# A change to a kernel

A Trainium2 kernel in Tile for eight cores. Each change is traced through the code before it is run; then its result is given, and at the end why.

## The inputs

From the reference program:

~~~python
kernel_name = 'mk_flamingo_gated_d1_seqx_r4_d6f9ee'
~~~

The reference program's inputs, by name, type and shape, before any split over the cores:

~~~text
x: bfloat16 [16, 100, 512]
ctx_512: bfloat16 [16, 361, 128]
g_xattn: bfloat16 [1]
g_ffn: bfloat16 [1]
L0_xattn_Wq: bfloat16 [512, 512]
L0_xattn_Wkv_expand: bfloat16 [1024, 128]
L0_xattn_Wout: bfloat16 [512, 512]
L0_ffn_router_w: bfloat16 [512, 8]
L0_ffn_gate_w: bfloat16 [8, 512, 1024]
L0_ffn_up_w: bfloat16 [8, 512, 1024]
L0_ffn_down_w: bfloat16 [8, 1024, 512]
~~~

## The kernel

This version passes the check below.

~~~python
from contextlib import ExitStack
from concourse import bass, libnrt, mybir
from concourse.kernels.custom_comms.operand import get_peer_info
BF = mybir.dt.bfloat16
F32 = mybir.dt.float32
AF = mybir.ActivationFunctionType
ALU = mybir.AluOpType
AX = mybir.AxisListType
T = 100
H = 512
NH = 16
HD = 32
NE = 8
NI = 1024
C = 128
GROUPS = [list(range(8))]
NEG = -1.0e30
OFF = 200
A = 32
FW = 528
def input_shard_spec():
    all8 = ("core_a", "core_b", "hbm")
    return {
        "x": (all8, None, None),
        "ctx_512": (all8, None, None),
    }
def kernel(tc, ins, outs):
    with ExitStack() as st:
        emit(tc, st, ins, outs[0])
def emit(tc, st, ins, out):
    nc = tc.nc
    cst = st.enter_context(tc.sbuf_pool(name="cst", bufs=1))
    wk = st.enter_context(tc.sbuf_pool(name="wk", bufs=2))
    pp_ = st.enter_context(tc.psum_pool(name="ps", bufs=2))
    BUFS = {"tp": 2, "s": 2, "mm": 2, "pr": 2}
    def ps(shape, dt, tag):
        return pp_.tile(shape, dt, name=tag, tag=tag, bufs=BUFS[tag])
    def sb(shape, dt, name):
        return cst.tile(shape, dt, name=name)
    x, ctx = ins["x"], ins["ctx_512"]
    x_sb = sb([T, 2, H], BF, "x_sb")
    ctx_sb = sb([T, 2, 128], BF, "ctx_sb")
    wq_sb = [sb([128, 2, H], BF, f"wq_sb{i}") for i in range(2)]
    wkv_sb = sb([128, 8, 128], BF, "wkv_sb")
    wo_sb = sb([128, 4, H], BF, "wo_sb")
    rw_sb = sb([128, 4, NE], BF, "rw_sb")
    g_sb = sb([128, 2], BF, "g_sb")
    gw = sb([128, 4, NI], BF, "gw")
    uw = sb([128, 4, NI], BF, "uw")
    dw = sb([128, 8, H], BF, "dw")
    wq_v = ins["L0_xattn_Wq"][:, :].rearrange("(o p) f -> p o f", p=128)
    wkv_v = ins["L0_xattn_Wkv_expand"][:, :].rearrange("(h p o) f -> h p o f", h=2, p=128)
    nc.sync.dma_start(out=x_sb[:, 0, :], in_=x[0])
    nc.sync.dma_start(out=wkv_sb[:, 0:4], in_=wkv_v[0])
    nc.sync.dma_start(out=ctx_sb[:], in_=ctx[:, 0:T, :].rearrange("b p f -> p b f"))
    nc.sync.dma_start(out=wq_sb[0][:], in_=wq_v[:, 0:2])
    nc.sync.dma_start(out=x_sb[:, 1, :], in_=x[1])
    nc.sync.dma_start(out=wq_sb[1][:], in_=wq_v[:, 2:4])
    nc.sync.dma_start(out=wkv_sb[:, 4:8], in_=wkv_v[1])
    nc.sync.dma_start(out=rw_sb[:], in_=ins["L0_ffn_router_w"][:, :].rearrange("(o p) f -> p o f", p=128))
    nc.sync.dma_start(out=wo_sb[:], in_=ins["L0_xattn_Wout"][:, :].rearrange("(o p) f -> p o f", p=128))
    nc.sync.dma_start(out=g_sb[:, 0:1], in_=ins["g_xattn"][:].unsqueeze(0).broadcast_to([128, 1]))
    nc.sync.dma_start(out=g_sb[:, 1:2], in_=ins["g_ffn"][:].unsqueeze(0).broadcast_to([128, 1]))
    pid = nc.sync.partition_id()
    nc.sync.dma_start(out=gw[:], in_=ins["L0_ffn_gate_w"][bass.ds(pid, 1)].rearrange("e (o p) f -> p (e o) f", p=128))
    nc.sync.dma_start(out=uw[:], in_=ins["L0_ffn_up_w"][bass.ds(pid, 1)].rearrange("e (o p) f -> p (e o) f", p=128))
    nc.sync.dma_start(out=dw[:], in_=ins["L0_ffn_down_w"][bass.ds(pid, 1)].rearrange("e (o p) f -> p (e o) f", p=128))
    idn = sb([128, 128], BF, "idn")
    zw = sb([128, 256], BF, "zw")
    warm = sb([128, 1], F32, "warm")
    mask1 = sb([T, 4, T], BF, "mask1")
    k_bd = [sb([128, 4, 4, T], BF, f"k_bd{b}") for b in range(2)]
    xT = [sb([128, 4, T], BF, f"xT{b}") for b in range(2)]
    w2 = sb([128, 4, NE], BF, "w2")
    selB = sb([104, 4, T], BF, "selB")
    ltri = sb([128, 128], BF, "ltri")
    ones = sb([128, 128], BF, "ones")
    v_aug = sb([T, 2, NH, HD + 1], BF, "v_aug")
    mhalf = sb([T, 2], F32, "mhalf")
    rhsB = [[sb([104, T], BF, f"rhsB{b}{m}") for m in range(4)] for b in range(2)]
    pT = [sb([T, NH, 128], BF, f"pT{b}") for b in range(2)]
    iotaL = sb([T, 2, 8, 16], BF, "iotaL")
    iotaC = sb([128, C], BF, "iotaC")
    rank8 = sb([T, NE], F32, "rank8")
    tg = sb([128, 2], F32, "tg")
    xn = sb([T, 2, H], BF, "xn")
    xnT = sb([128, 4, 2, T], BF, "xnT")
    wqT = sb([128, 4, H], BF, "wqT")
    woT = sb([128, 4, H], BF, "woT")
    wkvT = sb([128, 8, 128], BF, "wkvT")
    ctxT = sb([128, 2, T], BF, "ctxT")
    qT = [sb([128, 4, T], BF, f"qT{b}") for b in range(2)]
    rwc = sb([128, 4, NE], BF, "rwc")
    x2 = sb([T, 2, H], F32, "x2")
    xn2 = sb([T, 2, H], BF, "xn2")
    oh = sb([T, 2, NE], BF, "oh")
    pg = sb([T, 2], F32, "pg")
    tx = [sb([128, 2, FW], BF, f"tx{b}") for b in range(2)]
    rx = [sb([128, 2, FW], BF, f"rx{b}") for b in range(2)]
    ty = [[sb([128, 2, 256], BF, f"ty{b}{u}") for u in range(2)] for b in range(2)]
    ry = [[sb([128, 2, 256], BF, f"ry{b}{u}") for u in range(2)] for b in range(2)]
    HALVES = [slice(0, T // 2), slice(T // 2, T)]
    PIECES = [[(u, slice(0, T)) for u in range(2)], [(u, r) for u in range(2) for r in HALVES]]
    fin = [[sb([T, 8, 256], BF, f"fin{b}{k}") for k in range(len(PIECES[b]))] for b in range(2)]
    selT = [sb([128, 2, T], BF, f"selT{b}") for b in range(2)]
    COMPUTE = (mybir.EngineType.PE, mybir.EngineType.Activation, mybir.EngineType.DVE, mybir.EngineType.Pool)
    st.enter_context(tc.manual_schedule(engines=set(COMPUTE)))
    def copy(eng, out, in_):
        if eng == "a":
            nc.scalar.copy(out, in_)
        elif eng == "v":
            nc.vector.tensor_copy(out, in_)
        else:
            nc.gpsimd.tensor_copy(out, in_)
    def dummies(t, n, cols=128):
        for _ in range(n):
            nc.tensor.matmul(t, lhsT=zw[:, 0:t.shape[0]], rhs=zw[:, 0:cols], start=True, stop=True, skip_group_check=True)
    def fill(n, tag):
        dummies(ps([128, 128], F32, tag)[:], n)
    def step(g, n=1):
        for _ in range(n):
            next(g)
    def run(*gens):
        gens = list(gens)
        while gens:
            for g in list(gens):
                if next(g, g) is g:
                    gens.remove(g)
    nc.gpsimd.memset(mask1[:], 0.0)
    nc.vector.memset(zw[:], 0.0)
    nc.vector.memset(idn[:], 0.0)
    nc.vector.memset(selB[:], 0.0)
    nc.vector.memset(k_bd[0][:], 0.0)
    nc.vector.memset(mhalf[:], -0.5)
    nc.vector.memset(ones[:], 1.0)
    nc.scalar.activation(warm[:], zw[:, 0:1], AF.Exp)
    nc.scalar.copy(k_bd[1][:].rearrange("p m j t -> p (m j t)"), zw[:, 0:1].broadcast_to([128, 16 * T]))
    nc.gpsimd.affine_select(out=idn[:], in_=idn[:], pattern=[[-1, 128]], compare_op=ALU.not_equal, fill=1.0, base=0, channel_multiplier=1)
    nc.gpsimd.affine_select(out=mask1[:], in_=mask1[:], pattern=[[0, 4], [-1, T]], compare_op=ALU.is_ge, fill=NEG, base=0, channel_multiplier=1)
    nc.gpsimd.affine_select(out=selB[:], in_=selB[:], pattern=[[0, 4], [-1, T]], compare_op=ALU.not_equal, fill=1.0, base=-4, channel_multiplier=1)
    nc.gpsimd.affine_select(out=selB[0:4], in_=selB[0:4], pattern=[[-1, 4], [0, T]], compare_op=ALU.not_equal, fill=1.0, base=0, channel_multiplier=1)
    def mask_rows(b, m):
        nc.gpsimd.memset(rhsB[b][m][:], 0.0)
        nc.gpsimd.affine_select(out=rhsB[b][m][:], in_=rhsB[b][m][:], pattern=[[1, T]], compare_op=ALU.is_ge, fill=NEG, base=4, channel_multiplier=-1)
    fill(18, "pr")
    nmr = [sb([T, 1], F32, f"nmr{b}") for b in range(2)]
    rs = [sb([T, 1], F32, f"rs{b}") for b in range(2)]
    mv = [sb([T, 2], F32, f"mv{b}") for b in range(2)]
    def stats(b, src):
        s_ = wk.tile([T, 6], F32, name="stats")
        nc.vector.bn_stats(s_[:], src)
        yield
        nc.vector.bn_aggr(mv[b][:], s_[:])
        yield
        nc.vector.tensor_scalar(rs[b][:], mv[b][:, 1:2], 1e-5, None, ALU.add)
        nc.gpsimd.tensor_tensor(rs[b][:], rs[b][:], mhalf[:, 0:1], ALU.pow)
        yield
    def norm_in(b, eng=nc.vector):
        eng.tensor_scalar(xn[:, b, :], x_sb[:, b, :], mv[b][:, 0:1], rs[b][:], ALU.subtract, ALU.mult)
    def norm_in_T(b, eng):
        tp = ps([128, 4, T], BF, "mm")
        for k in range(4):
            nc.tensor.transpose(tp[:, k, :], xn[:, b, k * 128:(k + 1) * 128], idn[0:T, 0:T])
        copy(eng, xnT[:, :, b, :], tp[:])
    def wT_steps(dst, src, o, eng, tag="tp"):
        tp = ps([128, 4, 128], BF, tag)
        for k in range(4):
            nc.tensor.transpose(tp[:, k, :], src[:, k * 128:(k + 1) * 128], idn[:])
        yield
        copy(eng, dst[:, :, o * 128:(o + 1) * 128], tp[:])
        yield
    def wT_group(*args):
        run(wT_steps(*args))
    def q_proj(b, plan):
        m = 0
        for size, eng in plan:
            pq = ps([128, size, T], F32, "mm")
            for i in range(size):
                for k in range(4):
                    nc.tensor.matmul(pq[:, i, :], lhsT=wqT[:, k, (m + i) * 128:(m + i + 1) * 128], rhs=xnT[:, k, b, :], start=(k == 0), stop=(k == 3))
            yield
            if eng == "a":
                nc.scalar.mul(qT[b][:, m:m + size], pq[:], HD ** -0.5)
            else:
                nc.vector.tensor_scalar(qT[b][:, m:m + size], pq[:], HD ** -0.5, None, ALU.mult)
            m += size
            yield
    def wkv_T(hf, eng, tag="tp"):
        tp = ps([128, 4, 128], BF, tag)
        for k in range(4):
            nc.tensor.transpose(tp[:, k, :], wkv_sb[:, hf * 4 + k, :], idn[:])
        copy(eng, wkvT[:, hf * 4:hf * 4 + 4].rearrange("l m r -> l (m r)").rearrange("l (p o) -> l o p", o=4), tp[:])
    def ctx_T(eng, tag="tp"):
        tp = ps([128, 2, T], BF, tag)
        for b in range(2):
            nc.tensor.transpose(tp[:, b, :], ctx_sb[:, b, :], idn[0:T, 0:T])
        copy(eng, ctxT[:], tp[:])
    def k_proj(b, m2, engs, tag):
        pk = ps([128, 2, T], F32, tag)
        for i in range(2):
            nc.tensor.matmul(pk[:, i, :], lhsT=wkvT[:, 2 * m2 + i, :], rhs=ctxT[:, b, :], start=True, stop=True)
        yield
        for j in range(4):
            copy(engs[j], k_bd[b][32 * j:32 * j + 32, 2 * m2:2 * m2 + 2, j], pk[32 * j:32 * j + 32])
            yield
    def x_T(b, eng):
        tp = ps([128, 4, T], BF, "tp")
        for k in range(4):
            nc.tensor.transpose(tp[:, k, :], x_sb[:, b, k * 128:(k + 1) * 128], idn[0:T, 0:T])
        copy(eng, xT[b][:], tp[:])
    vp = {}
    def v_mm(b, tag):
        vp[b] = ps([T, H], F32, tag)
        nc.tensor.matmul(vp[b][:], lhsT=ctxT[:, b, :], rhs=wkvT[:, 4:8, :].rearrange("p a b -> p (a b)"), start=True, stop=True)
    def v_copy(b, eng):
        copy(eng, v_aug[:, b, :, 0:HD], vp[b][:].rearrange("p (h d) -> p h d", d=HD))
    def router_constants():
        pm = ps([128, NE], F32, "tp")
        for k in range(4):
            nc.tensor.matmul(pm[:], lhsT=ones[:], rhs=rw_sb[:, k, :], start=(k == 0), stop=(k == 3))
        nc.vector.scalar_tensor_tensor(rwc[:], pm[:].unsqueeze(1).broadcast_to([128, 4, NE]), -1.0 / H, rw_sb[:], ALU.mult, ALU.add)
    def exchange(dst, src, ns, stream, **kw):
        with tc.collective(replica_groups=GROUPS, shared_outs=[dst], sems=1, stream=stream) as cc:
            (recv,) = cc.sems
            inc = cc.remote_dma_broadcast_einops(dst, src, remote_sem=recv, **kw)
            cc.wait_inc(recv, inc, acquire=[dst], expected_ns=ns)
    def to_rank0(b, src):
        with tc.collective(replica_groups=GROUPS, shared_outs=[t[:] for t in fin[b]], sems=len(fin[b]), stream="f") as cc:
            for arm in tc.SwitchCoreId([mybir.EngineType.Pool], n=256):
                me = arm.logical % 8
                first = arm.logical - me
                def physical(rank):
                    p = libnrt.logical_to_physical_core_id(first + rank, arm.node_id_4, trn_type="TRN2")
                    return type(arm.pa).from_phys(p, node_id=arm.node_id_4)
                peer = get_peer_info(arm.pa, physical(0))
                for k, (u, r) in enumerate(PIECES[b]):
                    cc.remote_dma(fin[b][k][r, me, :], src[u][r], remote_sem=cc.sems[k], pid=peer.peer_pid, routing_id=peer.peer_routing_id, dma_engine_mask=peer.peer_dma_mask)
                if me == 0:
                    n = sum(bin(get_peer_info(physical(r), physical(0)).peer_dma_mask).count("1") for r in range(8))
                    for k, (u, r) in enumerate(PIECES[b]):
                        cc.wait_inc(cc.sems[k], n, acquire=[fin[b][k][r]], expected_ns=2500)
    negm = [sb([T, NH], BF, f"negm{b}") for b in range(2)]
    o_sb = [sb([T, NH, HD], BF, f"o_sb{b}") for b in range(2)]
    oT = [sb([128, 4, T], BF, f"oT{b}") for b in range(2)]
    pr = [None, None]
    mx = [sb([T, 8], F32, f"mx{b}") for b in range(2)]
    sel = [sb([T, 2, 8, 16], BF, f"sel{b}") for b in range(2)]
    s1p = {}
    def s1_a(b, m, tag="s"):
        p = s1p[b, m] = ps([T, 4, T], F32, tag)
        nc.tensor.matmul(p[:], lhsT=idn[0:T, 0:T], rhs=mask1[:], start=True, stop=False, skip_group_check=True)
    def s1_b(b, m):
        nc.tensor.matmul(s1p[b, m][:], lhsT=qT[b][:, m, :], rhs=k_bd[b][:, m], start=False, stop=True, skip_group_check=True)
    def s1_mm(b, m, tag="s"):
        s1_a(b, m, tag)
        s1_b(b, m)
    def s1_max(b, m):
        nc.vector.tensor_reduce(negm[b][:, 4 * m:4 * m + 4], s1p[b, m][:], axis=AX.X, op=ALU.max, negate=True)
    def negT(b, m, eng):
        tp = ps([4, T], BF, "tp")
        nc.tensor.transpose(tp[:], negm[b][:, 4 * m:4 * m + 4], idn[0:T, 0:T])
        copy(eng, rhsB[b][m][0:4, :], tp[:])
    s2p = {}
    def s2_a(b, m, tag="pr"):
        p = s2p[b, m] = ps([T, 4, T], F32, tag)
        for j in range(4):
            nc.tensor.matmul(p[:, j, :], lhsT=k_bd[b][:, m, j, :], rhs=qT[b][:, m, :], start=(j == 0), stop=False, skip_group_check=True)
    def s2_b(b, m):
        p = s2p[b, m]
        for j in range(4):
            nc.tensor.matmul(p[:, j, :], lhsT=selB[:, j, :], rhs=rhsB[b][m][:], start=False, stop=(j == 3), skip_group_check=True)
        nc.scalar.activation(pT[b][:, 4 * m:4 * m + 4, 0:T], p[:], AF.Exp)
    po = {}
    def pv_mm(b, hf, tag, warmers=0):
        po[hf] = ps([128, 8, HD + 1], F32, tag)
        dummies(po[hf][:, 0:3, :].rearrange("p a b -> p (a b)"), warmers, 3 * HD + 3)
        for i in range(8):
            h = hf * 8 + i
            nc.tensor.matmul(po[hf][:, i, :], lhsT=pT[b][:, h, :], rhs=v_aug[:, b, h, :], start=True, stop=True)
    def pv_norm(b, hf):
        rc = wk.tile([T, 8, 1], F32, name="rc")
        nc.vector.reciprocal(rc[:], po[hf][0:T, :, HD:HD + 1])
        yield
        nc.vector.tensor_tensor(o_sb[b][:, hf * 8:hf * 8 + 8, :], po[hf][0:T, :, 0:HD], rc[:].broadcast_to([T, 8, HD]), ALU.mult)
        yield
    def o_T(b, hf, eng, tag="tp"):
        tp = ps([128, 2, T], BF, tag)
        of = o_sb[b][:].rearrange("p h d -> p (h d)")
        for k in range(2):
            c = (2 * hf + k) * 128
            nc.tensor.transpose(tp[:, k, :], of[:, c:c + 128], idn[0:T, 0:T])
        dst = oT[b][:, 2 * hf:2 * hf + 2, :]
        if eng == "a":
            nc.scalar.activation(dst, tp[:], AF.Copy, scale=tg[:, 0:1])
        else:
            nc.vector.tensor_scalar(dst, tp[:], tg[:, 0:1], None, ALU.mult)
    def o_res(b, tag, warmers=0):
        pr[b] = ps([T, H], F32, tag)
        dummies(pr[b][:, 0:128], warmers)
        nc.tensor.matmul(pr[b][:], lhsT=idn[0:T, 0:T], rhs=x_sb[:, b, :], start=True, stop=False)
    def o_proj(b, ks=range(4)):
        for k in ks:
            nc.tensor.matmul(pr[b][:], lhsT=oT[b][:, k, :], rhs=woT[:, k, :], start=False, stop=(k == 3))
    def stats2(b):
        yield from stats(b, pr[b][:])
        yield
        nc.vector.tensor_scalar(nmr[b][:], mv[b][:, 0:1], rs[b][:], -1.0, ALU.mult, ALU.mult)
    def router_W2():
        pw = ps([128, 4, NE], F32, "tp")
        for k in range(4):
            for o in range(4):
                nc.tensor.matmul(pw[:, k, :], lhsT=wo_sb[:, o, k * 128:(k + 1) * 128], rhs=rwc[:, o, :], start=(o == 0), stop=(o == 3))
        nc.vector.tensor_copy(w2[:], pw[:])
    lgs = [None, None]
    def router_mm(b, warmers=0):
        lg = ps([T, 128], F32, "tp")
        dummies(lg[:], warmers)
        lg = lgs[b] = lg[:, 0:NE]
        for k in range(4):
            nc.tensor.matmul(lg, lhsT=xT[b][:, k, :], rhs=rwc[:, k, :], start=(k == 0), stop=False)
        for k in range(4):
            nc.tensor.matmul(lg, lhsT=oT[b][:, k, :], rhs=w2[:, k, :], start=False, stop=(k == 3))
    def router(b):
        lg = lgs[b]
        nc.vector.max(mx[b][:], lg)
        yield
        cand = wk.tile([T, NE], F32, name="cand")
        nc.vector.scalar_tensor_tensor(cand[:], lg, mx[b][:, 0:1], rank8[:], ALU.is_equal, ALU.mult)
        yield
        mx2 = wk.tile([T, 8], F32, name="mx2")
        nc.vector.max(mx2[:], cand[:])
        yield
        nc.vector.tensor_scalar(oh[:, b, :], cand[:], mx2[:, 0:1], None, ALU.is_equal)
        yield
    def norm2(b):
        nc.scalar.activation(xn2[:, b, :], x2[:, b, :], AF.Identity, bias=nmr[b][:], scale=rs[b][:])
    def keep_x2(b):
        nc.scalar.copy(x2[:, b, :], pr[b][:])
    def place(b, warmers=0):
        pp = ps([T, 128], F32, "tp")
        dummies(pp[:], warmers)
        nc.tensor.matmul(pp[:, 0:NE], lhsT=ltri[0:T, 0:T], rhs=oh[:, b, :], start=True, stop=True)
        pv = wk.tile([T, NE], F32, name="pv")
        nc.vector.scalar_tensor_tensor(pv[:], oh[:, b, :], -float(OFF), pp[:, 0:NE], ALU.mult, ALU.add)
        yield
        for h in range(2):
            nc.vector.tensor_tensor(sel[b][:, h], iotaL[:, h], pv[:].unsqueeze(2).broadcast_to([T, 8, 16]), ALU.is_equal)
            yield
    def dispatch(b, tags, warmers=0):
        sf = sel[b][:].rearrange("p h e a -> p h (e a)")
        for h in range(2):
            pd = ps([128, H], F32, tags[h])
            if h == 0:
                dummies(pd[:, 0:128], warmers)
            nc.tensor.matmul(pd[:], lhsT=sf[:, h, :], rhs=xn2[:, b, :], start=True, stop=True)
            copy("av"[h], tx[b][:, h, 0:H], pd[:])
        pf = ps([128, 2, 1 + NE], F32, "tp")
        for h in range(2):
            nc.tensor.matmul(pf[:, h, 0:1], lhsT=sf[:, h, :], rhs=ones[0:T, 0:1], start=True, stop=True)
            nc.tensor.matmul(pf[:, h, 1:1 + NE], lhsT=ones[0:T, :], rhs=oh[:, b, :], start=True, stop=True)
        nc.scalar.copy(tx[b][:, :, H:H + 1 + NE], pf[:])
        exchange(rx[b][:], tx[b][:], 2500, "d", rearrange="R (S a) h f -> S (R a) h f")
    def after(b):
        th = wk.tile([T, 1], F32, name="th")
        nc.gpsimd.tensor_scalar(th[:], mx[b][:, 0:1], rs[b][:], 0.5, ALU.mult, ALU.mult)
        nc.scalar.activation(th[:], th[:], AF.Tanh)
        nc.gpsimd.tensor_scalar(th[:], th[:], 0.5, 0.5, ALU.mult, ALU.add)
        nc.gpsimd.tensor_tensor(pg[:, b:b + 1], th[:], tg[0:T, 1:2], ALU.mult)
    def sel_T(b):
        sf = sel[b][:].rearrange("p h e a -> p h (e a)")
        tp = ps([128, 2, T], BF, "tp")
        for h in range(2):
            nc.tensor.transpose(tp[:, h, :], sf[:, h, :], idn[0:T, 0:T])
        nc.vector.tensor_copy(selT[b][:], tp[:])
    sel2 = [sb([128, 2, C], BF, f"selC{b}") for b in range(2)]
    xgT = [sb([128, 4, C], BF, f"xgT{b}") for b in range(2)]
    sT = [sb([128, 2, 128], BF, f"sT{b}") for b in range(2)]
    hT = [sb([128, 8, C], BF, f"hT{b}") for b in range(2)]
    y = [sb([C, H], BF, f"y{b}") for b in range(2)]
    def m_place(b, warmers=0):
        fl = rx[b][:, :, H]
        pp = ps([128, 128], F32, "tp")
        dummies(pp[:], warmers)
        nc.tensor.matmul(pp[:, 0:2], lhsT=ltri[:], rhs=fl, start=True, stop=False, skip_group_check=True)
        nc.tensor.matmul(pp[:, 1:2], lhsT=ones[:], rhs=rx[b][:, 0, H:H + 1], start=False, stop=True, skip_group_check=True)
        pv = wk.tile([128, 2], F32, name="pv2")
        nc.vector.scalar_tensor_tensor(pv[:], fl, -float(OFF), pp[:, 0:2], ALU.mult, ALU.add)
        yield
        for h in range(2):
            nc.vector.tensor_scalar(sel2[b][:, h, :], iotaC[:], pv[:, h:h + 1], None, ALU.is_equal)
            yield
    def m_gather(b, tag, warmers=0):
        for u in range(2):
            xg = ps([128, 2, C], F32, tag)
            if u == 0:
                dummies(xg[:, 0, :], warmers)
            for i in range(2):
                f = 2 * u + i
                for h in range(2):
                    nc.tensor.matmul(xg[:, i, :], lhsT=rx[b][:, h, f * 128:(f + 1) * 128], rhs=sel2[b][:, h, :], start=(h == 0), stop=(h == 1))
            copy("va"[u], xgT[b][:, 2 * u:2 * u + 2], xg[:])
    def m_selT(b):
        tp = ps([128, 2, 128], BF, "tp")
        for h in range(2):
            nc.tensor.transpose(tp[:, h, :], sel2[b][:, h, :], idn[:])
        nc.vector.tensor_copy(sT[b][:], tp[:])
    def m_up(b, q):
        tag = "pr" if q == 0 else "s"
        g_ps = ps([128, 4, C], F32, tag)
        u_ps = ps([128, 4, C], F32, tag)
        sg = wk.tile([128, 4, C], F32, name="sg")
        for (w, p_) in ((gw, g_ps), (uw, u_ps)):
            for i in range(4):
                it = q * 4 + i
                for f in range(4):
                    nc.tensor.matmul(p_[:, i, :], lhsT=w[:, f, it * 128:(it + 1) * 128], rhs=xgT[b][:, f, :], start=(f == 0), stop=(f == 3))
                if w is gw and i == 3:
                    nc.scalar.activation(sg[:], g_ps[:], AF.Silu)
                yield
        nc.vector.tensor_tensor(hT[b][:, q * 4:q * 4 + 4, :], sg[:], u_ps[:], ALU.mult)
        yield
    yp = {}
    def m_down(b, u):
        yp[u] = ps([C, 256], F32, "mm")
        down(b, u, 0)
    def down(b, u, q):
        cols = slice(u * 256, u * 256 + 256)
        for it in range(4 * q, 4 * q + 4):
            nc.tensor.matmul(yp[u][:], lhsT=hT[b][:, it, :], rhs=dw[:, it, cols], start=(it == 0), stop=(it == 7))
        if q == 1:
            copy("aa"[u], y[b][:, cols], yp[u][:])
    def m_return(b, u):
        cols = slice(u * 256, u * 256 + 256)
        if b == 0:
            pe = ps([128, 2, 256], F32, "mm")
            for h in range(2):
                nc.tensor.matmul(pe[:, h, :], lhsT=sT[b][:, h, :], rhs=y[b][:, cols], start=True, stop=True)
            copy("av"[u], ty[b][u][:], pe[:])
            return
        for h in range(2):
            pe = ps([128, 256], F32, "pr" if u == 0 else "s")
            nc.tensor.matmul(pe[:], lhsT=sT[b][:, h, :], rhs=y[b][:, cols], start=True, stop=True)
            copy("va"[h], ty[b][u][:, h, :], pe[:])
    def send_back(b):
        with tc.collective(replica_groups=GROUPS, shared_outs=[ry[b][0][:], ry[b][1][:]], sems=2, stream="r") as cc:
            inc = [cc.remote_dma_broadcast_einops(ry[b][u][:], ty[b][u][:], remote_sem=cc.sems[u], rearrange="R (S a) h f -> S (R a) h f") for u in range(2)]
            for u in range(2):
                cc.wait_inc(cc.sems[u], inc[u], acquire=[ry[b][u][:]], expected_ns=2500)
    over = sb([128, 2], F32, "over")
    flag = sb([1, 1], mybir.dt.int32, "flag")
    viol = [sb([128, NE], BF, f"viol{b}") for b in range(2)]
    def check_slots(b):
        nc.vector.tensor_scalar(viol[b][:], rx[b][:, 0, H + 1:H + 1 + NE], float(A), 4096.0, ALU.is_gt, ALU.mult)
    def check_counts(b):
        pc = ps([128, 2, NE], F32, "tp")
        nc.tensor.matmul(pc[:, 0, :], lhsT=ones[:], rhs=rx[b][:, 0, H + 1:H + 1 + NE], start=True, stop=True)
        nc.tensor.matmul(pc[:, 1, :], lhsT=ones[:], rhs=viol[b][:], start=True, stop=True)
        nc.vector.tensor_reduce(over[:, b:b + 1], pc[:], axis=AX.XY, op=ALU.max)
    def any_over():
        nc.vector.tensor_scalar(flag[:], over[0:1, 0:1], over[0:1, 1:2], 16.0 * C, ALU.max, ALU.is_gt)
    def all_experts():
        acc = sb([T, 2, H], F32, "acc")
        ohf = sb([T, 2, NE], F32, "ohf")
        hf = sb([128, 8, 2 * T], BF, "hf")
        zf = sb([T, 2, 2, 256], BF, "zf")
        nc.vector.tensor_copy(ohf[:], oh[:])
        for b in range(2):
            tp = ps([128, 4, T], BF, "tp")
            for k in range(4):
                nc.tensor.transpose(tp[:, k, :], xn2[:, b, k * 128:(k + 1) * 128], idn[0:T, 0:T])
            nc.vector.tensor_copy(xnT[:, :, b, :], tp[:])
        for e in range(NE):
            for w, name in ((gw, "gate"), (uw, "up"), (dw, "down")):
                nc.gpsimd.dma_start(out=w[:], in_=ins[f"L0_ffn_{name}_w"][e].rearrange("(o p) f -> p o f", p=128))
            for it in range(8):
                g_ps = ps([128, 2 * T], F32, "s")
                u_ps = ps([128, 2 * T], F32, "pr")
                for w, p_ in ((gw, g_ps), (uw, u_ps)):
                    for f in range(4):
                        nc.tensor.matmul(p_[:], lhsT=w[:, f, it * 128:(it + 1) * 128], rhs=xnT[:, f].rearrange("p b t -> p (b t)"), start=(f == 0), stop=(f == 3))
                sg = wk.tile([128, 2 * T], F32, name="sgf")
                nc.scalar.activation(sg[:], g_ps[:], AF.Silu)
                nc.vector.tensor_tensor(hf[:, it, :], sg[:], u_ps[:], ALU.mult)
            for b in range(2):
                y_ps = ps([T, H], F32, "mm")
                for it in range(8):
                    nc.tensor.matmul(y_ps[:], lhsT=hf[:, it, b * T:(b + 1) * T], rhs=dw[:, it, :], start=(it == 0), stop=(it == 7))
                if e == 0:
                    nc.vector.tensor_scalar(acc[:, b, :], y_ps[:], ohf[:, b, e:e + 1], None, ALU.mult)
                else:
                    nc.vector.scalar_tensor_tensor(acc[:, b, :], y_ps[:], ohf[:, b, e:e + 1], acc[:, b, :], ALU.mult, ALU.add)
        for b in range(2):
            for u in range(2):
                cols = slice(u * 256, u * 256 + 256)
                nc.vector.scalar_tensor_tensor(zf[:, b, u, :], acc[:, b, cols], pg[:, b:b + 1], x2[:, b, cols], ALU.mult, ALU.add)
                exchange(fin[0][u][:], zf[:, b, u, :], 4000, "all", repeat="R p f -> S p R f")
            for u in range(2):
                nc.gpsimd.dma_start(out=out[:, :, u * 256:u * 256 + 256].rearrange("(r b) t f -> b t r f", b=2)[b], in_=fin[0][u][:])
    def m_unsort(b, warmers=0):
        z = []
        for u in range(2):
            cols = slice(u * 256, u * 256 + 256)
            pz = ps([T, 256], F32, "mm")
            if u == 0:
                dummies(pz[:, 0:128], warmers)
            for h in range(2):
                nc.tensor.matmul(pz[:], lhsT=selT[b][:, h, :], rhs=ry[b][u][:, h, :], start=(h == 0), stop=(h == 1))
            z.append(wk.tile([T, 256], BF, name=f"z{u}"))
            nc.vector.scalar_tensor_tensor(z[u][:], pz[:], pg[:, b:b + 1], x2[:, b, cols], ALU.mult, ALU.add)
        to_rank0(b, z)
    def store(b):
        for arm in tc.SwitchCoreId([mybir.EngineType.SP], n=256):
            if arm.logical % 8 == 0:
                for k, (u, r) in enumerate(PIECES[b]):
                    nc.sync.dma_start(out=out[:, r, u * 256:u * 256 + 256].rearrange("(r b) t f -> b t r f", b=2)[b], in_=fin[b][k][r])
    x_T(0, "a")
    s0, s1_ = stats(0, x_sb[:, 0, :]), stats(1, x_sb[:, 1, :])
    step(s0, 3)
    for m in range(4):
        mask_rows(0, m)
    wkv_T(0, "a", "pr")
    ctx_T("v", "pr")
    norm_in(0)
    w0_, w1_ = wT_steps(wqT, wq_sb[0][:, 0, :], 0, "v", "tp"), wT_steps(wqT, wq_sb[0][:, 1, :], 1, "v", "tp")
    run(w0_)
    k00, k01 = k_proj(0, 0, "aaaa", "pr"), k_proj(0, 1, "aaaa", "pr")
    next(k00)
    next(k01)
    norm_in_T(0, "v")
    run(w1_)
    run(k00)
    run(k01)
    s1_a(0, 0)
    s1_a(0, 1)
    q0 = q_proj(0, ((1, "v"), (1, "v"), (1, "a"), (1, "a")))
    step(q0)
    w2_, w3_ = wT_steps(wqT, wq_sb[1][:, 0, :], 2, "v", "tp"), wT_steps(wqT, wq_sb[1][:, 1, :], 3, "a", "tp")
    next(w2_)
    next(w3_)
    step(q0)
    run(w2_)
    step(q0)
    run(w3_)
    s1_b(0, 0)
    wkv_T(1, "a", "pr")
    step(q0)
    s1_max(0, 0)
    s1_b(0, 1)
    step(q0)
    s1_max(0, 1)
    step(q0, 2)
    run(q0)
    nc.gpsimd.memset(v_aug[:, :, :, HD:HD + 1], 1.0)
    nc.gpsimd.memset(pT[0][:, :, T:128], 0.0)
    nc.gpsimd.iota(rank8[:], pattern=[[-1, NE]], base=8, channel_multiplier=0, allow_small_or_imprecise_dtypes=True)
    nc.gpsimd.memset(ltri[:], 1.0)
    nc.gpsimd.affine_select(out=ltri[:], in_=ltri[:], pattern=[[1, 128]], compare_op=ALU.is_gt, fill=0.0, base=0, channel_multiplier=-1)
    nc.gpsimd.iota(iotaL[:], pattern=[[16, 2], [0, 8], [1, 16]], base=-OFF, channel_multiplier=0, allow_small_or_imprecise_dtypes=True)
    for b in range(2):
        nc.gpsimd.memset(tx[b][:, :, H:FW], 0.0)
    for m in range(4):
        mask_rows(1, m)
    nc.gpsimd.memset(pT[1][:, :, T:128], 0.0)
    nc.gpsimd.iota(iotaC[:], pattern=[[1, C]], base=-OFF, channel_multiplier=0, allow_small_or_imprecise_dtypes=True)
    s1_mm(0, 2)
    s1_max(0, 2)
    negT(0, 0, "a")
    v_mm(0, "mm")
    s2_a(0, 0)
    v_copy(0, "a")
    s1_mm(0, 3)
    s1_max(0, 3)
    negT(0, 1, "a")
    s2_b(0, 0)
    negT(0, 2, "a")
    s2_a(0, 1)
    s2_b(0, 1)
    negT(0, 3, "a")
    s2_a(0, 2)
    s2_b(0, 2)
    router_constants()
    step(s1_, 3)
    norm_in(1, nc.gpsimd)
    s2_a(0, 3)
    pv_mm(0, 0, "s")
    s2_b(0, 3)
    nc.scalar.activation(tg[:], g_sb[:], AF.Tanh)
    run(pv_norm(0, 0))
    wT_group(woT, wo_sb[:, 0, :], 0, "v", "mm")
    wT_group(woT, wo_sb[:, 1, :], 1, "a", "mm")
    pv_mm(0, 1, "s")
    o_T(0, 0, "v")
    wT_group(woT, wo_sb[:, 2, :], 2, "a", "mm")
    run(pv_norm(0, 1))
    wT_group(woT, wo_sb[:, 3, :], 3, "a", "mm")
    router_W2()
    o_res(0, "pr")
    k10, k11 = k_proj(1, 0, "aaaa", "s"), k_proj(1, 1, "vvvv", "s")
    o_T(0, 1, "v", "mm")
    next(k10)
    next(k11)
    run(k10)
    run(k11)
    o_proj(0)
    router_mm(0)
    st, ro = stats2(0), router(0)
    norm_in_T(1, "a")
    next(st)
    next(ro)
    keep_x2(0)
    step(st, 2)
    run(ro)
    run(st)
    q1 = q_proj(1, ((2, "a"), (2, "a")))
    pl = place(0)
    next(pl)
    step(q1)
    norm2(0)
    step(q1)
    run(pl)
    step(q1)
    dispatch(0, ("mm", "mm"), 2)
    run(q1)
    s1_mm(1, 0, "s")
    s1_max(1, 0)
    s1_mm(1, 1, "s")
    s1_max(1, 1)
    s2_a(1, 0)
    negT(1, 0, "a")
    v_mm(1, "mm")
    v_copy(1, "a")
    s1_mm(1, 2, "s")
    s1_max(1, 2)
    negT(1, 1, "a")
    s2_b(1, 0)
    s1_mm(1, 3, "s")
    s1_max(1, 3)
    negT(1, 2, "a")
    s2_a(1, 1)
    s2_b(1, 1)
    negT(1, 3, "a")
    s2_a(1, 2)
    s2_b(1, 2)
    pv_mm(1, 0, "s")
    s2_a(1, 3)
    s2_b(1, 3)
    run(pv_norm(1, 0))
    nc.scalar.activation(warm[0:T, :], x_sb[:, 0, 0:1], AF.Silu)
    x_T(1, "v")
    pv_mm(1, 1, "s")
    o_T(1, 0, "v")
    run(pv_norm(1, 1))
    run(m_place(0))
    o_res(1, "s")
    m_gather(0, "mm")
    o_T(1, 1, "v")
    m0 = m_up(0, 0)
    step(m0, 1)
    o_proj(1)
    router_mm(1)
    st, ro = stats2(1), router(1)
    next(st)
    next(ro)
    step(m0, 3)
    keep_x2(1)
    step(st, 2)
    run(ro)
    step(m0, 2)
    pl = place(1)
    next(pl)
    run(st)
    norm2(1)
    run(pl)
    run(m0)
    check_slots(0)
    m1 = m_up(0, 1)
    step(m1, 2)
    dispatch(1, ("mm", "mm"))
    run(m1)
    after(0)
    after(1)
    m_selT(0)
    m_down(0, 0)
    sel_T(0)
    m_down(0, 1)
    sel_T(1)
    down(0, 0, 1)
    run(m_place(1))
    down(0, 1, 1)
    m_gather(1, "s")
    m_return(0, 0)
    m_return(0, 1)
    send_back(0)
    m0 = m_up(1, 0)
    step(m0, 4)
    check_slots(1)
    check_counts(0)
    m_selT(1)
    step(m0, 2)
    check_counts(1)
    m_unsort(0)
    store(0)
    run(m0)
    any_over()
    run(m_up(1, 1))
    m_down(1, 0)
    m_down(1, 1)
    down(1, 0, 1)
    down(1, 1, 1)
    m_return(1, 0)
    m_return(1, 1)
    send_back(1)
    m_unsort(1, 12)
    store(1)
    rv = nc.values_load(flag[0:1, 0:1], engines=COMPUTE, min_val=0, max_val=1, skip_runtime_bounds_check_because="0 or 1 by construction")
    with tc.If(rv > 0, preferred_fallthrough_block=False):
        all_experts()
~~~

## The check

Each version is built for the chip and then run in the instruction-level simulator with its race detector on. The run must end, and the outputs must be finite and agree with the reference within bounds. A version can fail by a data race, a semaphore race, a deadlock, NaN or inf, wrong values, a read of memory that it has not written, or a refusal by the build. The simulator fills memory that was never written with NaN and refuses most reads of bytes that still belong to an earlier tile. Tile gives a tile its slot at its first write; tiles of one tag take their slots in the order in which the code first writes them, while other ready work may be reordered; a deadlock over slots is found when the kernel is built.

## Change 1, to the kernel above

~~~diff
--- before.py
+++ after.py
@@ -239,6 +239,8 @@
                     n = sum(bin(get_peer_info(physical(r), physical(0)).peer_dma_mask).count("1") for r in range(8))
                     for k, (u, r) in enumerate(PIECES[b]):
                         cc.wait_inc(cc.sems[k], n, acquire=[fin[b][k][r]], expected_ns=2500)
+    pq = sb([T, 8, T], BF, "pq")
+    negq = sb([T, 8], F32, "negq")
     negm = [sb([T, NH], BF, f"negm{b}") for b in range(2)]
     o_sb = [sb([T, NH, HD], BF, f"o_sb{b}") for b in range(2)]
     oT = [sb([128, 4, T], BF, f"oT{b}") for b in range(2)]
@@ -255,7 +257,17 @@
         s1_a(b, m, tag)
         s1_b(b, m)
     def s1_max(b, m):
-        nc.vector.tensor_reduce(negm[b][:, 4 * m:4 * m + 4], s1p[b, m][:], axis=AX.X, op=ALU.max, negate=True)
+        dst = negq[:, 4 * m:4 * m + 4] if QROWS[b][m] else negm[b][:, 4 * m:4 * m + 4]
+        nc.vector.tensor_reduce(dst, s1p[b, m][:], axis=AX.X, op=ALU.max, negate=True)
+    QROWS = [(True, True, False, False), (False, False, False, False)]
+    def exps(b, m):
+        for h in range(4 * m, 4 * m + 4):
+            nc.scalar.activation(pq[:, h, :], s1p[b, m][:, h - 4 * m, :], AF.Exp, bias=negq[:, h:h + 1])
+    def p_T(b, m, eng="v"):
+        tp = ps([T, 4, T], BF, "tp")
+        for j in range(4):
+            nc.tensor.transpose(tp[:, j, :], pq[:, 4 * m + j, :], idn[0:T, 0:T])
+        copy(eng, pT[b][:, 4 * m:4 * m + 4, 0:T], tp[:])
     def negT(b, m, eng):
         tp = ps([4, T], BF, "tp")
         nc.tensor.transpose(tp[:], negm[b][:, 4 * m:4 * m + 4], idn[0:T, 0:T])
@@ -516,7 +528,7 @@
     x_T(0, "a")
     s0, s1_ = stats(0, x_sb[:, 0, :]), stats(1, x_sb[:, 1, :])
     step(s0, 3)
-    for m in range(4):
+    for m in range(2, 4):
         mask_rows(0, m)
     wkv_T(0, "a", "pr")
     ctx_T("v", "pr")
@@ -530,19 +542,20 @@
     run(w1_)
     run(k00)
     run(k01)
-    s1_a(0, 0)
-    s1_a(0, 1)
+    s1_a(0, 0, "s")
+    s1_a(0, 1, "s")
     q0 = q_proj(0, ((1, "v"), (1, "v"), (1, "a"), (1, "a")))
     step(q0)
     w2_, w3_ = wT_steps(wqT, wq_sb[1][:, 0, :], 2, "v", "tp"), wT_steps(wqT, wq_sb[1][:, 1, :], 3, "a", "tp")
     next(w2_)
     next(w3_)
+    s1_a(0, 2, "pr")
     step(q0)
     run(w2_)
     step(q0)
     run(w3_)
     s1_b(0, 0)
-    wkv_T(1, "a", "pr")
+    wkv_T(1, "a", "tp")
     step(q0)
     s1_max(0, 0)
     s1_b(0, 1)
@@ -562,64 +575,65 @@
         mask_rows(1, m)
     nc.gpsimd.memset(pT[1][:, :, T:128], 0.0)
     nc.gpsimd.iota(iotaC[:], pattern=[[1, C]], base=-OFF, channel_multiplier=0, allow_small_or_imprecise_dtypes=True)
-    s1_mm(0, 2)
+    exps(0, 0)
+    s1_b(0, 2)
     s1_max(0, 2)
-    negT(0, 0, "a")
+    s1_a(0, 3, "pr")
+    s1_b(0, 3)
+    s1_max(0, 3)
+    exps(0, 1)
     v_mm(0, "mm")
-    s2_a(0, 0)
-    v_copy(0, "a")
-    s1_mm(0, 3)
-    s1_max(0, 3)
-    negT(0, 1, "a")
-    s2_b(0, 0)
-    negT(0, 2, "a")
-    s2_a(0, 1)
-    s2_b(0, 1)
-    negT(0, 3, "a")
-    s2_a(0, 2)
+    negT(0, 2, "v")
+    s2_a(0, 2, "mm")
+    negT(0, 3, "v")
     s2_b(0, 2)
+    p_T(0, 0)
+    s2_a(0, 3, "mm")
+    s2_b(0, 3)
+    p_T(0, 1)
+    v_copy(0, "v")
     router_constants()
+    wo0, wo1, wo2, wo3 = [wT_steps(woT, wo_sb[:, o, :], o, "aaaa"[o], "pr") for o in range(4)]
+    next(wo0)
+    next(wo1)
+    pv_mm(0, 0, "s")
+    run(wo0)
+    run(wo1)
+    pv_mm(0, 1, "s")
+    run(pv_norm(0, 0))
+    next(wo2)
+    next(wo3)
+    run(pv_norm(0, 1))
+    o_T(0, 0, "v", "mm")
+    nc.scalar.activation(tg[:], g_sb[:], AF.Tanh)
+    run(wo2)
+    run(wo3)
+    router_W2()
+    o_T(0, 1, "v", "mm")
     step(s1_, 3)
-    norm_in(1, nc.gpsimd)
-    s2_a(0, 3)
-    pv_mm(0, 0, "s")
-    s2_b(0, 3)
-    nc.scalar.activation(tg[:], g_sb[:], AF.Tanh)
-    run(pv_norm(0, 0))
-    wT_group(woT, wo_sb[:, 0, :], 0, "v", "mm")
-    wT_group(woT, wo_sb[:, 1, :], 1, "a", "mm")
-    pv_mm(0, 1, "s")
-    o_T(0, 0, "v")
-    wT_group(woT, wo_sb[:, 2, :], 2, "a", "mm")
-    run(pv_norm(0, 1))
-    wT_group(woT, wo_sb[:, 3, :], 3, "a", "mm")
-    router_W2()
+    k10, k11 = k_proj(1, 0, "aaaa", "s"), k_proj(1, 1, "vvvv", "s")
     o_res(0, "pr")
-    k10, k11 = k_proj(1, 0, "aaaa", "s"), k_proj(1, 1, "vvvv", "s")
-    o_T(0, 1, "v", "mm")
     next(k10)
     next(k11)
+    o_proj(0)
     run(k10)
-    run(k11)
-    o_proj(0)
     router_mm(0)
     st, ro = stats2(0), router(0)
-    norm_in_T(1, "a")
     next(st)
     next(ro)
     keep_x2(0)
     step(st, 2)
     run(ro)
+    norm_in(1, nc.gpsimd)
     run(st)
-    q1 = q_proj(1, ((2, "a"), (2, "a")))
     pl = place(0)
     next(pl)
-    step(q1)
     norm2(0)
-    step(q1)
     run(pl)
-    step(q1)
-    dispatch(0, ("mm", "mm"), 2)
+    dispatch(0, ("pr", "mm"), 2)
+    run(k11)
+    norm_in_T(1, "a")
+    q1 = q_proj(1, ((2, "a"), (2, "a")))
     run(q1)
     s1_mm(1, 0, "s")
     s1_max(1, 0)
@@ -641,31 +655,32 @@
     negT(1, 3, "a")
     s2_a(1, 2)
     s2_b(1, 2)
-    pv_mm(1, 0, "s")
+    run(m_place(0))
+    m_gather(0, "mm")
     s2_a(1, 3)
     s2_b(1, 3)
+    pv_mm(1, 0, "s")
+    nc.scalar.activation(warm[0:T, :], x_sb[:, 0, 0:1], AF.Silu)
     run(pv_norm(1, 0))
-    nc.scalar.activation(warm[0:T, :], x_sb[:, 0, 0:1], AF.Silu)
     x_T(1, "v")
     pv_mm(1, 1, "s")
-    o_T(1, 0, "v")
     run(pv_norm(1, 1))
-    run(m_place(0))
-    o_res(1, "s")
-    m_gather(0, "mm")
-    o_T(1, 1, "v")
     m0 = m_up(0, 0)
     step(m0, 1)
+    o_T(1, 0, "v")
+    step(m0, 1)
+    o_T(1, 1, "v")
+    step(m0, 1)
+    o_res(1, "s")
     o_proj(1)
     router_mm(1)
     st, ro = stats2(1), router(1)
     next(st)
     next(ro)
-    step(m0, 3)
     keep_x2(1)
     step(st, 2)
     run(ro)
-    step(m0, 2)
+    step(m0, 3)
     pl = place(1)
     next(pl)
     run(st)
~~~

### Trace

1. The hunks in order.
 - New `pq` [100,8,100] bf16 and `negq` [100,8] fp32 in `cst`: 1632 bytes per partition.
 - `s1_max` picks `negq` or `negm` by `QROWS`. New `exps` (ACT, PSUM to `pq`) and `p_T` (PE to tag `tp`, then a copy to `pT`).
 - `mask_rows(0, m)` only for m = 2, 3.
 - `s1_a(0, 2, "pr")` opened early; `wkv_T(1)` moves from `pr` to `tp`.
 - Batch-0 attention reordered: `exps`/`p_T` for m = 0, 1; `s2_a(0,2)` and `s2_a(0,3)` on `mm`; `v_copy` late on DVE; woT transposes on `pr`; the writer of `tg`, both `o_T(0, ..)` calls, `norm_in(1)` and `k11` moved; `dispatch(0)` on ("pr","mm").
 - Batch 1: `m_place(0)`, `m_gather(0)`, `o_T(1, ..)`, `o_res(1)` and the steps of `m0` moved.

2. Are the new operands legal? `exps` reads `s1p[b, m][:, h - 4 * m, :]` on ScalarE, which may read PSUM, and its bias `negq[:, h:h + 1]` is a [100,1] fp32 pointer, a form the Trainium skill (ScalarE: Activation LUTs) allows. `p_T` makes a bf16 tile of 4*100*2 = 800 bytes per partition, inside a 2 KiB bank. `QROWS` is assigned before the first call of `s1_max`, so the closure finds it.

3. Does every reader of `negq` and `pq` follow its writer? `s1_max(0,0)` writes `negq` columns 0..3 and `s1_max(0,1)` columns 4..7. `exps(0,0)` reads columns 0..3 and writes `pq` heads 0..3; `exps(0,1)` takes 4..7. `p_T(0,0)` and `p_T(0,1)` come after them. Batch 1 has all-False `QROWS` and stays in `negm`. Closed by the call order.

4. Is the layout of `pT` kept? Scores `s1p` are [query, head, key] with `mask1` keeping query >= key. `pq` has the same layout, and the transpose gives [key, head, query], which is what `s2_a` yields with `lhsT=k_bd`. The exponent takes minus the row maximum, and the ones column of `v_aug` normalises. Values agree.

5. Does anything read the unmasked `rhsB[0][0]` or `rhsB[0][1]`? Apart from `mask_rows`, only `negT` writes and `s2_b` reads them, and for batch 0 all three are now called with m = 2 and 3 only. No reader remains.

6. Tag `pr`: fill, `wkv_T(0)`, `ctx_T`, k00, k01, s1(0,2), s1(0,3), wo0, wo1, wo2, wo3, `o_res(0)`, dispatch. The k00 and k01 copies precede `s1_a(0, 2, "pr")`. wo0 and wo1 follow both `s1_max` calls, and wo2, wo3 follow `run(wo0)`, `run(wo1)`. `pr[0]` ends with `keep_x2(0)` and `stats2`, before `s2_a(1, 0)`. No slot is awaited from a later instruction.

7. Tag `mm`: q_proj tiles, then `vp[0]`, s2(0,2), s2(0,3). Can `s2_a(0, 3, "mm")` deadlock? `v_copy(0, "v")` stands after the `p_T(0, 1)` copy on DVE, so a strict rotation onto the slot of `vp[0]` would close a cycle: PE waits for `v_copy`, which stands behind a copy that needs PE. But slots come from whichever is free. In the passing code, `dispatch(0, ("mm", "mm"), 2)` ran while the second tile of `q1` was held until `run(q1)`, and its second tile could only take the slot of the first. Likewise s2(0,2) is released by its Exp in `s2_b(0, 2)`, before `s2_a(0, 3)`. The cycle does not form.

8. Tag `s`: s1(0,0) and s1(0,1) live until `exps`; `pv_mm(0, 0)` and `pv_mm(0, 1)` follow both. k10 and k11 follow both `pv_norm` runs. `k11` stays open across `dispatch(0)`, which uses `pr`, `mm` and `tp` only, and `run(k11)` precedes `s1_mm(1, 0, "s")`. `o_res(1, "s")` follows `run(pv_norm(1, 1))`. Tag `tp` holds only short tiles around the moved calls; w2_ and w3_ are emptied before `wkv_T(1, "a", "tp")`.

9. Do the accumulations survive? `s1_a(0, 2)` starts with `start=True` and `s1_b(0, 2)` adds later; between them that tile keeps its bank, so no other start clears its written-bits. The same holds for s1(0,0) and s1(0,1).

10. Who writes `tg` before its first reader? Its only writer is `nc.scalar.activation(tg[:], g_sb[:], AF.Tanh)`. In the old order it stood before `run(pv_norm(0, 0))`, thus ahead of `o_T(0, 0, "v")`. The new order is: `run(pv_norm(0, 1))`, `o_T(0, 0, "v", "mm")`, then the activation into `tg`. With eng "v", `o_T` issues `nc.vector.tensor_scalar(dst, tp[:], tg[:, 0:1], None, ALU.mult)`. So the first access to `tg` is a read of column 0 on 128 partitions.

11. Could a dependency still put the writer first? Tile derives dependencies from access history in program order: for this pair it sees a read followed by a write, so the later ACT write must wait for the DVE read. `manual_schedule` covers both engines. `tg` is a `cst` tile of its own name, and no memset or DMA touches it; `g_sb` is the DMA target, `tg` is not. No line closes this. The bytes at that read are unwritten, and `tg` has not even got its slot, since that comes at the first write. If the read were let through, `oT[0][:, 0:2]` would be NaN and would spread into `o_proj(0)` and `router_mm(0)`.

12. Remaining places. `o_T(0, 1, "v", "mm")` and batch 1 follow the `tg` write. `m0` is stepped 1+1+1+3 and then run out, so `u_ps` is first written after `g_ps` is complete. `norm_in(1)` follows `step(s1_, 3)` and precedes `norm_in_T(1, "a")`. `m_gather(0, "mm")` follows `run(m_place(0))`.

13. Forecast: one fault stands, certain on every schedule: `o_T(0, 0, "v", "mm")` reads `tg[:, 0:1]` ahead of its sole writer. It should be met as a read of never-written memory; NaN in the outputs would be only the later consequence.

Verdict before the run: it reads memory that it has not written, or goes out of bounds (chance of passing: 3 in 100).

### Result

The version read memory that it had not written, or went out of bounds.

~~~text
concourse.bass_interp.WorkerFailure: Worker process crashed during simulation: 1 (exit code 1), 2 (exit code 1), 3 (exit code 1), 4 (exit code 1), 5 (exit code 1), 6 (exit code 1), 7 (exit code 1), 8 (exit code 1)
Worker 1 raised RuntimeError: Attempt to read data for sbuf tensor tg_157 (id: 42) accessed memory that's uninitialized
(The other workers' errors are in this exception's `raised`, and on stderr.)
~~~

## Trying a fix

Step 10 of the trace found this fault. The message's uninitialized SBUF tensor `tg_157` is `tg`, read by `o_T(0, 0, "v", "mm")` before its sole writer; workers 1 to 8 crashed alike. The Tanh into `tg` has to stand ahead of that call.

~~~diff
--- before.py
+++ after.py
@@ -605,6 +605,6 @@
     next(wo3)
     run(pv_norm(0, 1))
+    nc.scalar.activation(tg[:], g_sb[:], AF.Tanh)
     o_T(0, 0, "v", "mm")
-    nc.scalar.activation(tg[:], g_sb[:], AF.Tanh)
     run(wo2)
     run(wo3)
~~~

With the two lines exchanged, Tile sees the write of `tg` first, so the DVE read waits for ACT. The Tanh needs only `g_sb`, loaded by DMA, so no engine cycle arises and no tile or PSUM slot is added. Later readers of `tg` stay behind it. The remaining risk is a second fault that the early crash hid, in the reordered attention or the exchange; none is visible in the code, which weighs for a pass. Chance of passing: 90 in 100.

The patched version passed the check.

The pass confirms that the order of the Tanh and `o_T(0, 0, "v", "mm")` was the whole fault for this check, and the fault is cured; the patched version was not run on a chip. The only added order is the read after its write. No part of the change is lost. By the order of the code, the activation's former place, just before `run(pv_norm(0, 0))`, should also serve (not run). No run tested the other hunks alone.

## Why change 1 failed

The deciding rule is that a read must follow a write of the same bytes; it comes from the check and the message, and the order from the code. In the passing kernel the activation stood before `run(pv_norm(0, 0))`, ahead of both `o_T` calls for batch 0.

The results on a chip could be wrong too (not run): the code gives the multiply leftover SBUF bytes in place of tanh of the gate, so half of `oT[0]` would be scaled by whatever those bytes hold, and `o_proj(0)` and `router_mm(0)` take it in.

The trace in hindsight. Steps 10 and 11 decided it, and they hold: the order of writer and reader, then the check that nothing else fills `tg`.

The recounts agree: `pq` takes 1600 bytes and `negq` 32, so 1632; the `p_T` tile takes 800 bytes.

Step 7 rested on an inference from the passing `dispatch(0, ("mm", "mm"), 2)` about free slots. The result settles it: the version built and reached simulation, so no slot deadlock was found. The patched version's pass bears out steps 3, 4, 6, 8 and 9 as far as the check can show. The NaN path in step 11 was not run.

To carry over. When a change reorders calls around a one-time producer such as the Tanh into `tg`, find the first reader inside each helper that was moved, including scalar operands, and confirm that the only writer still stands ahead of it.
